# A change to a kernel

A Trainium2 kernel in raw Bass for eight cores. Each change is traced through the code before it is run; then its result is given, and at the end why.

## The inputs

From the reference program:

~~~python
kernel_name = 'mk_rec_standalone_d1_rec_r8_54cc5c'
~~~

The reference program's inputs, by name, type and shape, before any split over the cores:

~~~text
r_emb: float32 [2048, 320]
L0_rec_bn_weight: float32 [320]
L0_rec_bn_bias: float32 [320]
L0_rec_bn_mean: float32 [320]
L0_rec_bn_var: float32 [320]
L0_rec_se_w1: float32 [5, 40]
L0_rec_se_w2: float32 [40, 5]
L0_rec_w_bl: float32 [8, 8]
L0_rec_d_w1: float32 [1024, 12480]
L0_rec_d_b1: float32 [1024]
L0_rec_d_w2: float32 [512, 1024]
L0_rec_d_b2: float32 [512]
L0_rec_d_w3: float32 [1, 512]
L0_rec_d_b3: float32 [1]
~~~

## The kernel

This version passes the check below. Parts that the changes do not touch are left out, as marked.

~~~python
import concourse.bass as bass
from concourse import mybir
CORES = 8
BATCH, FIELDS, EMB = 2048, 40, 8
ROWS = FIELDS * EMB
HID1, HID2, RED = 1024, 512, 5
BN_EPS = 1e-5
P = 128
HALF = P // 2
NB = BATCH // CORES
BTILES = NB // P
BANK = 512
HALVES = HID1 // BANK
GROUP = HALF // EMB
PHASES = 2
ROT = GROUP
KT2 = HID1 // P
PER_BANK = BANK // P
PARTS = 2
LOW_ROW = 32
B2_STEP = 86
BLOCKS = [(0, 1), (2, 3), (4, 4), (1, 3), (3, 2)]
NATURAL = 3
LEFT = [(0, 1), (0, 2), (3, 2), (2, 3)]
SHIFTED = 3
LEFT_RUNS = [(1, 1, 0, 1), (0, 0, 0, 2), (1, 2, 1, 2), (0, 3, 2, 1)]
SPLIT_ROTATION = (0, 1)
CROSS = [(0, 1), (0, 2), (0, 4), (1, 3), (2, 2)]
CROSS_IN_PLACE = [(0, 1), (0, 2), (0, 4), (1, 3), (3, 2)]
def within_tiles():
    mine = [[("step", dl, ((ph, g), (ph, g + 1))) for dl in (1, 2, 3) for g in (0, 2)] + [("four", ph)]
            for ph in range(PHASES)]
    mixed = [("rest",)] + [("step", dl, ((0, 4), (1, 4))) for dl in (1, 2, 3)]
    return [mine[0], mixed + mine[1]]
def feature_tiles():
    tiles = []
    for ph, within in enumerate(within_tiles()):
        for c in range(ROT):
            tiles += [("cross", ph, c, j, blk) for j, blk in (CROSS if c else CROSS_IN_PLACE)]
            share = -(-len(within) // (ROT - c)) if c or ph else 0
            tiles += within[:share]
            within = within[share:]
    return tiles
TILES = feature_tiles()
NT = len(TILES)
BN_COLS, WBL_COLS, MASK_COLS, SE1_COLS = 4 * len(BLOCKS), EMB, P, NATURAL * RED
HEAD = BN_COLS + WBL_COLS + MASK_COLS + SE1_COLS
WARM_UP = 8
FIRST, SECOND, THIRD, STACK = 0, 32, 64, 96
W_RAW = 6
W_RING = 4
P_RING = 4
LEFT_RING = 4
WITHIN_RING = 6
SPLIT = 3
W2_STEP = 76
W2_ROTATION = 6
BN_ORDER = [0, 1, 2, 4, 3]
T_ORDER = [1, 0, 2]
SQUEEZE_AT, EXCITE_AT = 4, 8
def build():
    f32, f32r = mybir.dt.float32, mybir.dt.float32r
    ALU, ACT = mybir.AluOpType, mybir.ActivationFunctionType
    from contextlib import ExitStack
    nc = bass.Bass("TRN2", target_bir_lowering=False)
    def arg(name, shape):
        return nc.dram_tensor(name, shape, f32, kind="ExternalInput").ap()
    x_rows = arg("x_rows", (P, len(BLOCKS), NB))
    head_rows = arg("head_rows", (P, HEAD))
    identity = arg("identity", (P, P))
    se2_cols = arg("se2_cols", (RED, NATURAL * P))
    w1 = arg("w1", (NT, P, HID1))
# ... lines 73 to 77 left out
    out = nc.dram_tensor("out", (BTILES, P, 1), f32, kind="ExternalOutput").ap()
    ctx = ExitStack()
    def sb(name, shape, dt=f32):
        return ctx.enter_context(nc.sbuf_tensor(name, shape, dt))
    def sem(name):
        return ctx.enter_context(nc.semaphore(name))
    wraw = sb("wraw", [P, W_RAW, HID1])
    whi = sb("whi", [P, W_RING, HID1], f32r)
    wlo = sb("wlo", [P, W_RING, HID1], f32r)
    praw = sb("praw", [P, P_RING, NB])
    phi = sb("phi", [P, P_RING, NB], f32r)
    plo = sb("plo", [P, P_RING, NB], f32r)
    v_tab = sb("v_tab", [P, PHASES, len(BLOCKS), NB])
    t_tab = sb("t_tab", [P, PHASES, NATURAL, NB])
    t_twice = sb("t_twice", [P, PHASES, 2, 2, NB])
    left = sb("left", [P, LEFT_RING, SHIFTED, NB])
# ... lines 94 to 104 left out
    head = sb("head", [P, HEAD])
    bn = head[:, 0:BN_COLS].rearrange("p (k n) -> p k n", k=len(BLOCKS))
    wbl = head[:, BN_COLS:BN_COLS + WBL_COLS]
    mask = head[:, BN_COLS + WBL_COLS:HEAD - SE1_COLS]
    se1 = head[:, HEAD - SE1_COLS:HEAD].rearrange("p (k r) -> p k r", k=NATURAL)
    bn_work = sb("bn_work", [P, 6, len(BLOCKS)])
    diag = sb("diag", [P, P])
    idle = sb("idle", [P, BANK], mybir.dt.bfloat16)
    ident = sb("ident", [P, P])
# ... lines 114 to 119 left out
    ones = sb("ones", [P, P], f32r)
    b2_parts = sb("b2_parts", [P, HID2 // PARTS], f32r)
    b2_round = sb("b2_round", [P, HID2 // PARTS], f32r)
    warm = sb("warm", [1, 2])
    bank = ctx.enter_context(nc.psum_tensor("bank", [P, 8, BANK], f32))
    def h1_bank(bt, half):
        return bank[:, HALVES * bt + half, :]
    SMALL = HALVES * BTILES
    SQUEEZE = SMALL + NATURAL
    def turned_bank(half):
        return bank[:, SMALL + half, :]
    def h2_bank(bt, part):
        return h1_bank(0, 0) if bt and part else bank[:, SMALL + HALVES + bt, :]
    y_bank = h1_bank(0, 1)
    def last_columns(bt, part):
        return bt == BTILES - 1 and part == PARTS - 1
    def h2_row(bt):
        return wraw[:, bt, 0:HID2]
    head_in, se_in, ident_in, tail_in, w2_in = (sem(n) for n in ("head_in", "se_in", "ident_in", "tail_in", "w2_in"))
    x_in = [sem(f"x_in{part}") for part in range(2)]
    warm_set, idle_set = sem("warm_set"), sem("idle_set")
    bn_step, bn_root, centred, scaled, diag_ready = (sem(n) for n in ("bn_step", "bn_root", "centred", "scaled", "diag_ready"))
    v_ready = [sem(f"v_ready{blk}") for blk in range(len(BLOCKS))]
    t_psum, t_ready = sem("t_psum"), sem("t_ready")
# ... lines 144 to 147 left out
    left_in = [sem(f"left_in{s}") for s in range(LEFT_RING)]
    within_in = [sem(f"within_in{s}") for s in range(WITHIN_RING)]
    w_in = [sem(f"w_in{s}") for s in range(W_RAW)]
    w_first = sem("w_first")
    products, p_hi, p_lo = sem("products"), sem("p_hi"), sem("p_lo")
    w_hi, w_lo = sem("w_hi"), sem("w_lo")
    tile_done = sem("tile_done")
# ... lines 155 to 158 left out
    b2_cleared, b2_hi, b2_lo = sem("b2_cleared"), sem("b2_hi"), sem("b2_lo")
# ... lines 160 to 166 left out
    rotations = sorted(crosses)
    shifted = [r for r in rotations if r[1]]
    def left_dmas(ph, c):
        return 8 if (ph, c) == SPLIT_ROTATION else 4
    def within_dmas(tile):
        return 4 if tile[0] == "rest" else 8
    def left_slot(ph, c):
        return shifted.index((ph, c)) % LEFT_RING
    def left_count(ph, c):
        at = shifted.index((ph, c))
        return 16 * sum(left_dmas(*r) for r in shifted[at % LEFT_RING:at + 1:LEFT_RING])
    def within_slot(n):
        return withins.index(n) % WITHIN_RING
    def within_count(n):
        at = withins.index(n)
        return 16 * sum(within_dmas(TILES[m]) for m in withins[at % WITHIN_RING:at + 1:WITHIN_RING])
    def rows_of(n):
        return HALF if TILES[n][0] == "rest" else P
    def operands(n):
        tile, rows = TILES[n], rows_of(n)
        if tile[0] == "cross":
            _, ph, c, j, blk = tile
            if n == 0:
                t = bank[:, SMALL, 0:NB]
            elif c == 0:
                t = t_tab[:, ph, 0 if j == 0 else 1, :]
            else:
                t = left[:, left_slot(ph, c), j, :]
            return t, v_tab[:, ph, blk, :]
        return within[0:rows, within_slot(n), 0, :], within[0:rows, within_slot(n), 1, :]
    def group_rows(tab, ph, g, r0, rows):
        p0 = g % 2 * HALF + r0
        return tab[p0:p0 + rows, ph, g // 2, :]
    with ctx, nc.Block() as block:
        @block.sync
        def _(sp):
            def load_right():
                for blk in range(NATURAL, len(BLOCKS)):
                    for h, g in enumerate(BLOCKS[blk]):
                        sp.dma_start(v_tab[h * HALF:(h + 1) * HALF, 1, blk, :],
                                     group_rows(v_tab, 1, g, 0, HALF)).then_inc(right_in, 16)
            def load_twice(ph):
                for copy in range(2):
                    for odd in range(2):
                        sp.dma_start(t_twice[copy * HALF:(copy + 1) * HALF, ph, :, odd, :],
                                     t_tab[odd * HALF:(odd + 1) * HALF, ph, 0:2, :]).then_inc(twice_in[ph], 16)
            def load_left(ph, c):
                slot, signal = left_slot(ph, c), left_in[left_slot(ph, c)]
                at = shifted.index((ph, c))
                if at >= LEFT_RING:
                    sp.wait_ge(products, crosses[shifted[at - LEFT_RING]][-1] + 1)
                for h, g, j, n in sorted(LEFT_RUNS, key=lambda run: run[1] < 2):
                    if (ph, c) == SPLIT_ROTATION:
                        sp.wait_ge(t_ready, T_ORDER.index(g // 2) + 1)
                        runs = [(0, group_rows(t_tab, ph, g, c * EMB, HALF - c * EMB)),
                                (HALF - c * EMB, group_rows(t_tab, ph, g, 0, c * EMB))]
                    else:
                        runs = [(0, t_twice[c * EMB:c * EMB + HALF, ph, g // 2, g % 2, :])]
                    for r0, src in runs:
                        rows = src.shape[0]
                        dst = left[h * HALF + r0:h * HALF + r0 + rows, slot, j:j + n, :]
                        sp.dma_start(dst, src.unsqueeze(1).to_broadcast([rows, n, NB])).then_inc(signal, 16)
            def load_within(n):
                slot, at, tile = within_slot(n), withins.index(n), TILES[n]
                signal = within_in[slot]
                if at >= WITHIN_RING:
                    sp.wait_ge(products, withins[at - WITHIN_RING] + 1)
                def move(side, p0, rows, ph, g, r0):
                    sp.dma_start(within[p0:p0 + rows, slot, side, :],
                                 group_rows((t_tab, v_tab)[side], ph, g, r0, rows)).then_inc(signal, 16)
                if tile[0] == "step":
                    straight = HALF - EMB * tile[1]
# ... lines 239 to 245 left out
                    for q, (ph, g) in enumerate(quarters):
                        move(0, q * HALF // 2, HALF // 2, ph, g, 0)
                        move(1, q * HALF // 2, HALF // 2, ph, g, HALF // 2)
            sp.dma_start(head[:], head_rows).then_inc(head_in, 16)
            sp.dma_start(wraw[:, 0, :], w1[0]).then_inc(w_first, 16)
            sp.dma_start(v_tab[:, 0, 2:, :], x_rows[:, 2:, :]).then_inc(x_in[1], 16)
            sp.dma_start(se2[:], se2_cols).then_inc(se_in, 16)
            load_left(0, 1)
            load_twice(0)
            sp.wait_ge(t_ready, NATURAL)
            sp.wait_ge(v_ready[0], 1)
            sp.wait_ge(v_ready[1], 1)
            sp.wait_ge(v_ready[2], 1)
            load_within(withins[0])
            sp.wait_ge(twice_in[0], 64)
            load_left(0, 2)
            for n, tile in enumerate(TILES):
# ... lines 263 to 265 left out
                elif crosses[tile[1], tile[2]][0] == n:
                    _, ph, c, _, _ = tile
                    if (ph, c) == (1, 1):
                        sp.wait_ge(twice_in[1], 64)
                    if c and (ph, c) > (0, 2):
                        load_left(ph, c)
                    at = rotations.index((ph, c))
                    if (ph, c) == (0, ROT - 2):
                        sp.wait_ge(gated, 2 * NATURAL)
                        load_right()
                        load_twice(1)
                    if (ph, c) == (1, 0):
                        sp.dma_start(ident[:], identity).then_inc(ident_in, 16)
                        sp.dma_start(b1s[:], b1.to_broadcast([P, HID1])).then_inc(tail_in, 16)
                        sp.dma_start(b2s[:], b2.to_broadcast([P, HID2])).then_inc(tail_in, 16)
                        sp.dma_start(w3s[:], w3.to_broadcast([P, HID2])).then_inc(tail_in, 16)
                        sp.dma_start(b3s[:], b3.to_broadcast([P, 1])).then_inc(tail_in, 16)
                    if W2_ROTATION <= at < W2_ROTATION + KT2:
                        k = at - W2_ROTATION
                        sp.dma_start(w2raw[:, k, :], w2[:, k, :]).then_inc(w2_in, 16)
            sp.wait_ge(y_ready, 1)
            sp.dma_start(out.rearrange("b p o -> b (p o)"), y_row[:]).then_inc(out_done, 16)
            sp.wait_ge(out_done, 16)
        @block.gpsimd
        def _(pool):
            nc.gpsimd.memset(ones[:].bitcast(f32), 1.0).then_inc(b2_cleared, 1)
            nc.gpsimd.memset(b2_parts[:].bitcast(f32), 0.0).then_inc(b2_cleared, 1)
            for n in range(1, NT):
                ahead = min(W_RAW, 3 + n // 4)
                if 1 <= n <= 2:
                    pool.wait_ge(x_in[n - 1], 16)
                if n >= ahead:
                    pool.wait_ge(w_lo, n - ahead + 1)
                pool.dma_start(wraw[:, n % W_RAW, :], w1[n]).then_inc(w_in[n % W_RAW], 16)
        @block.scalar
        def _(act):
            def round_w(n):
                if n == 0:
                    act.wait_ge(w_first, 16)
                else:
                    act.wait_ge(w_in[n % W_RAW], 16 * (n // W_RAW + (n % W_RAW > 0)))
                if n >= W_RING:
                    act.wait_ge(tile_done, n - W_RING + 1)
                nc.scalar.activation(whi[:, n % W_RING, :], wraw[:, n % W_RAW, :], ACT.Copy).then_inc(w_hi, 1)
            def round_feature(n):
                act.wait_ge(products, n + 1)
                if n >= P_RING:
                    act.wait_ge(tile_done, n - P_RING + 1)
                rows = rows_of(n)
                nc.scalar.activation(phi[0:rows, n % P_RING, :], praw[0:rows, n % P_RING, :], ACT.Copy).then_inc(p_hi, 1)
            def copy_t(blk):
                act.wait_ge(t_psum, blk + 1)
                nc.scalar.activation(t_tab[:, 0, blk, :], bank[:, SMALL + blk, 0:NB], ACT.Copy).then_inc(t_ready, 1)
            def normalize(blk):
                act.wait_ge(centred, BN_ORDER.index(blk) + 1)
                act.wait_ge(scaled, 1)
                x = v_tab[:, 0, blk, :]
                nc.scalar.activation(x, x, ACT.Identity, scale=bn_work[:, 5, blk:blk + 1],
                                     bias=bn[:, blk, 1:2]).then_inc(v_ready[blk], 1)
            act.dma_start(v_tab[:, 0, 0:2, :], x_rows[:, 0:2, :]).then_inc(x_in[0], 16)
            act.wait_ge(warm_set, 1)
            nc.scalar.activation(warm[:, 1:2], warm[:, 0:1], ACT.Sqrt)
            act.wait_ge(bn_step, 1)
            nc.scalar.activation(bn_work[:, 1, :], bn_work[:, 0, :], ACT.Sqrt).then_inc(bn_root, 1)
            round_w(0)
            copy_t(1)
            normalize(2)
            act.wait_ge(products, 1)
            copy_t(0)
            round_w(1)
            normalize(4)
            round_feature(1)
            copy_t(2)
            normalize(3)
            for n in range(2, NT):
                round_w(n)
                round_feature(n)
                if n == SQUEEZE_AT + 1:
                    act.wait_ge(parts_cleared, 2)
                    act.wait_ge(se_in, 16)
                    for at in (FIRST, SECOND):
                        nc.scalar.activation(se2_parts[at:at + RED, :], se2[:], ACT.Copy).then_inc(squeeze_hi, 1)
                    act.wait_ge(squeeze_done, 1)
                    for at in (FIRST, THIRD):
                        nc.scalar.activation(squeezed_parts[at:at + RED, :], squeezed[:], ACT.Copy).then_inc(squeeze_hi, 1)
                if n == W2_STEP - 1:
                    nc.scalar.activation(warm[:, 1:2], warm[:, 0:1], ACT.Sigmoid)
                if 0 <= n - W2_STEP < KT2:
                    k = n - W2_STEP
                    if k == 0:
                        act.wait_ge(w2_in, 16 * KT2)
                    nc.scalar.activation(w2hi[:, k, :], w2raw[:, k, :], ACT.Copy).then_inc(w2_hi, 1)
                if n == B2_STEP:
                    act.wait_ge(tail_in, 64)
                    act.wait_ge(b2_cleared, 2)
                    for row, dst in ((0, b2_parts), (LOW_ROW, b2_round)):
                        nc.scalar.activation(dst[row:row + 1, :], b2s[row:row + 1, HID2 - HID2 // PARTS:], ACT.Copy).then_inc(b2_hi, 1)
            for bt in range(BTILES):
                for half in range(HALVES):
                    act.wait_ge(h1_turned, HALVES * bt + half + 1)
                    nc.scalar.activation(h1hi[:, bt, half, :], turned_bank(half), ACT.Relu).then_inc(h1_hi, 1)
            act.wait_ge(tail_in, 64)
            act.wait_ge(y_turned, 1)
            nc.scalar.activation(y_row[:], y_bank[0:BTILES, 0:P], ACT.Sigmoid, bias=b3s[0:BTILES, :]).then_inc(y_ready, 1)
        @block.vector
        def _(dve):
            def product(n):
                tile, rows = TILES[n], rows_of(n)
                if tile[0] == "cross":
                    _, ph, c, j, blk = tile
                    if n == 0:
                        dve.wait_ge(t_psum, 1)
                    elif c == 0:
                        if ph == 0:
                            dve.wait_ge(t_ready, 2)
                    else:
                        dve.wait_ge(left_in[left_slot(ph, c)], left_count(ph, c))
                    if ph == 0:
                        dve.wait_ge(v_ready[blk], 1)
                    elif blk >= NATURAL:
                        dve.wait_ge(right_in, 64)
                else:
                    dve.wait_ge(within_in[within_slot(n)], within_count(n))
                if n >= P_RING:
                    dve.wait_ge(p_lo, n - P_RING + 1)
                if tile[0] == "cross" and tile[2] == 0 and tile[3] == 1:
                    if ph == 0:
                        dve.wait_ge(v_ready[len(BLOCKS) - 1], 1)
                    for h in range(2):
                        last = nc.vector.tensor_tensor(praw[h * HALF:(h + 1) * HALF, n % P_RING, :], t_tab[0:HALF, ph, h, :],
                                                       v_tab[0:HALF, ph, NATURAL + h, :], ALU.mult)
                    last.then_inc(products, 1)
                    return
                a, b = operands(n)
                nc.vector.tensor_tensor(praw[0:rows, n % P_RING, :], a, b, ALU.mult).then_inc(products, 1)
            def split_w(n):
                dve.wait_ge(w_hi, n + 1)
                nc.vector.tensor_tensor(wlo[:, n % W_RING, :], wraw[:, n % W_RAW, :], whi[:, n % W_RING, :].bitcast(f32),
                                        ALU.subtract).then_inc(w_lo, 1)
            def split_feature(n):
                rows, slot = rows_of(n), n % P_RING
                dve.wait_ge(p_hi, n + 1)
                dst = phi[HALF:P, slot, :] if rows == HALF else plo[:, slot, :]
                nc.vector.tensor_tensor(dst, praw[0:rows, slot, :], phi[0:rows, slot, :].bitcast(f32),
                                        ALU.subtract).then_inc(p_lo, 1)
            def squeeze():
                dve.wait_ge(squeeze_psum, 1)
                nc.vector.tensor_scalar(squeezed[:], bank[0:RED, SQUEEZE, 0:NB], 1.0 / EMB, 0.0, ALU.mult, ALU.max)\
                    .then_inc(squeeze_done, 1)
            def split_squeeze():
                dve.wait_ge(squeeze_hi, 4)
                nc.vector.tensor_tensor(se2_parts[THIRD:THIRD + RED, :], se2[:], se2_parts[FIRST:FIRST + RED, :].bitcast(f32),
                                        ALU.subtract).then_inc(squeeze_lo, 1)
                nc.vector.tensor_tensor(squeezed_parts[SECOND:SECOND + RED, :], squeezed[:],
                                        squeezed_parts[FIRST:FIRST + RED, :].bitcast(f32), ALU.subtract).then_inc(squeeze_lo, 1)
            def gate(blk):
                dve.wait_ge(gate_psum, blk + 1)
                for tab in (v_tab, t_tab):
                    nc.vector.scalar_tensor_tensor(tab[:, 1, blk, :], bank[:, SMALL + blk, 0:NB], 0.0, tab[:, 0, blk, :],
                                                   ALU.max, ALU.mult).then_inc(gated, 1)
            var_eps, root, inv, sq, corr, scale = (bn_work[:, i, :] for i in range(6))
            nc.vector.memset(idle[:], 0.0).then_inc(idle_set, 1)
            nc.vector.memset(warm[:], 1.0).then_inc(warm_set, 1)
            nc.vector.memset(squeezed_parts[:].bitcast(f32), 0.0).then_inc(parts_cleared, 1)
            nc.vector.memset(se2_parts[:].bitcast(f32), 0.0).then_inc(parts_cleared, 1)
            def centre(blk):
                x = v_tab[:, 0, blk, :]
                nc.vector.tensor_scalar(x, x, bn[:, blk, 2:3], bn[:, blk, 0:1], ALU.subtract, ALU.mult).then_inc(centred, 1)
            def normalize(blk):
                x = v_tab[:, 0, blk, :]
                nc.vector.tensor_scalar(x, x, scale[:, blk:blk + 1], bn[:, blk, 1:2], ALU.mult, ALU.add).then_inc(v_ready[blk], 1)
            dve.wait_ge(head_in, 16)
            nc.vector.tensor_scalar(var_eps, bn[:, :, 3], BN_EPS, None, ALU.add).then_inc(bn_step, 1)
            nc.vector.tensor_tensor(diag[:].rearrange("p (i d) -> p i d", d=EMB),
                                    mask.rearrange("p (i d) -> p i d", d=EMB),
                                    wbl.unsqueeze(1).to_broadcast([P, P // EMB, EMB]), ALU.mult).then_inc(diag_ready, 1)
            dve.wait_ge(bn_root, 1)
            nc.vector.reciprocal(inv, root).then_inc(bn_step, 1)
            dve.wait_ge(bn_step, 2)
            nc.vector.tensor_tensor(sq, inv, var_eps, ALU.mult).then_inc(bn_step, 1)
            dve.wait_ge(bn_step, 3)
            nc.vector.scalar_tensor_tensor(corr, sq, -0.5, inv, ALU.mult, ALU.mult).then_inc(bn_step, 1)
            dve.wait_ge(bn_step, 4)
            nc.vector.scalar_tensor_tensor(scale, corr, 1.5, inv, ALU.add, ALU.mult).then_inc(scaled, 1)
            dve.wait_ge(x_in[0], 16)
            for blk in range(2):
                centre(blk)
                dve.wait_ge(scaled, 1)
                dve.wait_ge(centred, blk + 1)
                normalize(blk)
            dve.wait_ge(v_ready[TILES[0][4]], 1)
            dve.wait_ge(t_psum, 1)
            nc.vector.tensor_tensor(phi[:, 0, :], *operands(0), ALU.mult).then_inc(p_hi, 1)
            product(0)
            dve.wait_ge(products, 1)
            split_feature(0)
            dve.wait_ge(x_in[1], 16)
            centre(2)
            split_w(0)
            centre(4)
            product(1)
            centre(3)
            for n in range(1, NT):
                split_w(n)
                split_feature(n)
                if n < NT - 1:
                    product(n + 1)
                if n == SQUEEZE_AT:
                    squeeze()
# ... lines 475 to 478 left out
                if 0 <= n - W2_STEP < KT2:
                    k = n - W2_STEP
                    dve.wait_ge(w2_hi, k + 1)
                    nc.vector.tensor_tensor(w2lo[:, k, :], w2raw[:, k, :], w2hi[:, k, :].bitcast(f32),
                                            ALU.subtract).then_inc(w2_lo, 1)
                if n == B2_STEP + 1:
                    dve.wait_ge(b2_hi, 2)
                    row = slice(LOW_ROW, LOW_ROW + 1)
                    nc.vector.tensor_tensor(b2_parts[row, :], b2s[row, HID2 - HID2 // PARTS:], b2_round[row, :].bitcast(f32),
                                            ALU.subtract).then_inc(b2_lo, 1)
            dve.wait_ge(tail_in, 64)
            for bt in range(BTILES):
                for half in range(HALVES):
                    cols = slice(half * BANK, (half + 1) * BANK)
                    dve.wait_ge(h1_psum, HALVES * bt + half + 1)
                    nc.vector.tensor_tensor(h1[:, bt, cols], h1_bank(bt, half), b1s[:, cols], ALU.add).then_inc(h1_ready, 1)
                for half in range(HALVES):
                    dve.wait_ge(h1_hi, HALVES * bt + half + 1)
                    nc.vector.scalar_tensor_tensor(h1lo[:, bt, half, :], turned_bank(half), 0.0,
                                                   h1hi[:, bt, half, :].bitcast(f32), ALU.max, ALU.subtract).then_inc(h1_lo, 1)
            for bt in range(BTILES):
                for part in range(PARTS):
# ... lines 501 to 505 left out
                    if not last_columns(bt, part):
                        nc.vector.tensor_tensor(row, total, b2s[:, cols], ALU.add).then_inc(h2_biased, 1)
                        dve.wait_ge(h2_biased, at + 1)
                        total = row
                    nc.vector.scalar_tensor_tensor(row, total, 0.0, w3s[:, cols], ALU.max, ALU.mult,
                                                   accum_out=y[:, bt, part:part + 1]).then_inc(y_sum, 1)
        @block.tensor
        def _(pe):
            def squeeze(blk):
                pe.wait_ge(v_ready[blk], 1)
                rows = HALF if blk == NATURAL - 1 else P
                return nc.tensor.matmul(bank[0:RED, SQUEEZE, 0:NB], se1[0:rows, blk, :], v_tab[0:rows, 0, blk, :],
                                        start=blk == 0, stop=blk == NATURAL - 1)
            def excite():
                pe.wait_ge(squeeze_lo, 2)
                pe.wait_ge(t_ready, NATURAL)
                for blk in range(NATURAL):
                    nc.tensor.matmul(bank[:, SMALL + blk, 0:NB], se2_parts[:, blk * P:(blk + 1) * P], squeezed_parts[:],
                                     start=True, stop=True).then_inc(gate_psum, 1)
            def layer1_first():
                cols = [slice(bt * P, (bt + 1) * P) for bt in range(BTILES)]
                def products(p_part, w_part, start):
                    for bt in range(BTILES):
                        for h in range(HALVES):
                            last = nc.tensor.matmul(h1_bank(bt, h), p_part[:, 0, cols[bt]], w_part[:, 0, h * BANK:(h + 1) * BANK],
                                                    start=start, stop=False)
                    return last
                products(phi, whi, True)
                pe.wait_ge(p_lo, 1)
                products(plo, whi, False)
                pe.wait_ge(w_lo, 1)
                return products(phi, wlo, False)
            def layer1(n, bt):
                slot, ws = n % P_RING, n % W_RING
                cols = slice(bt * P, (bt + 1) * P)
                whole, lo = phi[:, slot, cols], plo[:, slot, cols]
                final = n == NT - 1
                w = [[part[:, ws, h * BANK:(h + 1) * BANK] for h in range(HALVES)] for part in (whi, wlo)]
                if rows_of(n) == HALF:
                    for h in range(HALVES):
                        nc.tensor.matmul(h1_bank(bt, h), whole, w[0][h], start=False, stop=False)
                    for h in range(HALVES):
                        last = nc.tensor.matmul(h1_bank(bt, h), whole, w[1][h], start=False, stop=False)
                    return last
                if final:
                    for h in range(HALVES):
                        nc.tensor.matmul(h1_bank(bt, h), whole, w[0][h], start=False, stop=False)
                        nc.tensor.matmul(h1_bank(bt, h), whole, w[1][h], start=False, stop=False)
                        last = nc.tensor.matmul(h1_bank(bt, h), lo, w[0][h], start=False, stop=True)
                        last.then_inc(h1_psum, 1)
                    return None
                for h in range(HALVES):
                    nc.tensor.matmul(h1_bank(bt, h), whole, w[0][h], start=False, stop=False)
                pe.wait_ge(w_lo, n + 1)
                for h in range(HALVES):
                    nc.tensor.matmul(h1_bank(bt, h), whole, w[1][h], start=False, stop=False)
                pe.wait_ge(p_lo, n + 1)
                for h in range(HALVES):
                    last = nc.tensor.matmul(h1_bank(bt, h), lo, w[0][h], start=False, stop=False)
                return last
            def tile_ready(n):
                pe.wait_ge(w_hi, n + 1)
                pe.wait_ge(p_hi, n + 1)
                if rows_of(n) == HALF or n == NT - 1:
                    pe.wait_ge(w_lo, n + 1)
                    pe.wait_ge(p_lo, n + 1)
            def turn(bt):
                pe.wait_ge(ident_in, 16)
                for half in range(HALVES):
                    pe.wait_ge(h1_ready, HALVES * bt + half + 1)
                    if bt:
                        pe.wait_ge(h1_lo, HALVES * (bt - 1) + half + 1)
                    for q in range(PER_BANK):
                        k = half * PER_BANK + q
                        last = nc.tensor.transpose(turned_bank(half)[:, q * P:(q + 1) * P], h1[:, bt, k * P:(k + 1) * P], ident[:])
                    last.then_inc(h1_turned, 1)
            def layer2(bt, half, part, cols):
                pe.wait_ge(h1_lo, HALVES * bt + half + 1)
                for q in range(PER_BANK):
                    k = half * PER_BANK + q
                    hi, lo = (part[:, bt, half, q * P:(q + 1) * P] for part in (h1hi, h1lo))
                    dst = h2_bank(bt, part)[:, cols]
                    nc.tensor.matmul(dst, hi, w2hi[:, k, cols], start=k == 0 and not last_columns(bt, part), stop=False)
                    nc.tensor.matmul(dst, hi, w2lo[:, k, cols], start=False, stop=False)
                    last = nc.tensor.matmul(dst, lo, w2hi[:, k, cols], start=False, stop=k == KT2 - 1)
                return last
            def turn_sum(part):
                pe.wait_ge(y_sum, PARTS * (BTILES - 1) + part + 1)
                return nc.tensor.matmul(y_bank[0:BTILES, 0:P], y[:, :, part], ident[:], start=part == 0, stop=part == PARTS - 1)
            def project(blk):
                pe.wait_ge(v_ready[blk], 1)
                nc.tensor.matmul(bank[:, SMALL + blk, 0:NB], diag[:], v_tab[:, 0, blk, :], start=True, stop=True).then_inc(t_psum, 1)
            pe.wait_ge(idle_set, 1)
            for _ in range(WARM_UP):
                nc.tensor.matmul(bank[:, SQUEEZE, :], idle[:, 0:P], idle[:], start=True, stop=True)
            pe.wait_ge(diag_ready, 1)
            project(0)
            project(1)
            for n in range(NT - SPLIT):
                tile_ready(n)
# ... lines 606 to 616 left out
            for n in range(NT - SPLIT, NT):
                tile_ready(n)
                layer1(n, 0)
            pe.wait_ge(w2_lo, KT2)
            pe.wait_ge(gated, 2 * NATURAL)
            for n in range(NT - SPLIT, NT):
                if n == NT - 1:
# ... lines 624 to 629 left out
            for part in range(PARTS):
                cols = slice(part * HID2 // PARTS, (part + 1) * HID2 // PARTS)
                if last_columns(1, part):
                    pe.wait_ge(b2_lo, 1)
                    nc.tensor.matmul(h2_bank(1, part)[:, cols], ones[:], b2_parts[:], start=True, stop=False)
                for half in range(HALVES):
                    last = layer2(1, half, part, cols)
                last.then_inc(h2_psum, 1)
            for part in range(PARTS):
                last = turn_sum(part)
# ... lines 640 to 645 left out
    def columns(phase, i, j):
        first = ((0 if phase else len(pair)) + pair[i, j]) * EMB
        return list(range(first, first + EMB))
    order = []
    for tile in TILES:
        rows = []
# ... lines 652 to 656 left out
        elif tile[0] == "step":
# ... lines 658 to 671 left out
def kernel(**inputs):
    import numpy as np
    from concourse.bass_utils import run_bass_kernel_spmd
    def get(name):
        return np.asarray(inputs["L0_rec_" + name])
    def by_block(a):
        groups = a.reshape(-1, HALF, a.shape[1])
        return groups[np.array(BLOCKS)].reshape(len(BLOCKS), P, -1).transpose(1, 0, 2)
    bn = np.stack([get("bn_weight"), get("bn_bias"), get("bn_mean"), get("bn_var")], axis=1)
    field_of = np.arange(P) // EMB
    shared = {
        "head_rows": np.concatenate([by_block(bn).reshape(P, BN_COLS),
                                     np.tile(get("w_bl").T, (P // EMB, 1)),
# ... lines 685 to 701 left out
~~~

## The check

Each version is built for the chip and then run in the instruction-level simulator with its race detector on. The run must end, and the outputs must be finite and agree with the reference within bounds. A version can fail by a data race, a semaphore race, a deadlock, NaN or inf, wrong values, a read of memory that it has not written, or a refusal by the build. The simulator fills memory that was never written with NaN and refuses most reads of bytes that still belong to an earlier tile.

## Change 1, to the kernel above

~~~diff
--- before.py
+++ after.py
@@ -10,6 +10,7 @@
 NB = BATCH // CORES
 BTILES = NB // P
 BANK = 512
+HALF_BANK = BANK // 2
 HALVES = HID1 // BANK
 GROUP = HALF // EMB
 PHASES = 2
@@ -45,7 +46,7 @@
 NT = len(TILES)
 BN_COLS, WBL_COLS, MASK_COLS, SE1_COLS = 4 * len(BLOCKS), EMB, P, NATURAL * RED
 HEAD = BN_COLS + WBL_COLS + MASK_COLS + SE1_COLS
-WARM_UP = 8
+WARM_UP = 6
 FIRST, SECOND, THIRD, STACK = 0, 32, 64, 96
 W_RAW = 6
 W_RING = 4
@@ -56,6 +57,7 @@
 W2_STEP = 76
 W2_ROTATION = 6
 BN_ORDER = [0, 1, 2, 4, 3]
+BY_QUEUE = 2
 T_ORDER = [1, 0, 2]
 SQUEEZE_AT, EXCITE_AT = 4, 8
 def build():
@@ -107,7 +109,7 @@
     wbl = head[:, BN_COLS:BN_COLS + WBL_COLS]
     mask = head[:, BN_COLS + WBL_COLS:HEAD - SE1_COLS]
     se1 = head[:, HEAD - SE1_COLS:HEAD].rearrange("p (k r) -> p k r", k=NATURAL)
-    bn_work = sb("bn_work", [P, 6, len(BLOCKS)])
+    bn_work = sb("bn_work", [P, 7, len(BLOCKS)])
     diag = sb("diag", [P, P])
     idle = sb("idle", [P, BANK], mybir.dt.bfloat16)
     ident = sb("ident", [P, P])
@@ -136,7 +138,8 @@
     def h2_row(bt):
         return wraw[:, bt, 0:HID2]
     head_in, se_in, ident_in, tail_in, w2_in = (sem(n) for n in ("head_in", "se_in", "ident_in", "tail_in", "w2_in"))
-    x_in = [sem(f"x_in{part}") for part in range(2)]
+    x_in = [sem(f"x_in{part}") for part in range(4)]
+    bn_in, left_split = sem("bn_in"), sem("left_split")
     warm_set, idle_set = sem("warm_set"), sem("idle_set")
     bn_step, bn_root, centred, scaled, diag_ready = (sem(n) for n in ("bn_step", "bn_root", "centred", "scaled", "diag_ready"))
     v_ready = [sem(f"v_ready{blk}") for blk in range(len(BLOCKS))]
@@ -148,7 +151,8 @@
     left_in = [sem(f"left_in{s}") for s in range(LEFT_RING)]
     within_in = [sem(f"within_in{s}") for s in range(WITHIN_RING)]
     w_in = [sem(f"w_in{s}") for s in range(W_RAW)]
-    w_first = sem("w_first")
+    w_first = [sem(f"w_first{part}") for part in range(HALVES + 1)]
+    w_half, w_half_lo = sem("w_half"), sem("w_half_lo")
     products, p_hi, p_lo = sem("products"), sem("p_hi"), sem("p_lo")
     w_hi, w_lo = sem("w_hi"), sem("w_lo")
     tile_done = sem("tile_done")
@@ -167,7 +171,7 @@
     rotations = sorted(crosses)
     shifted = [r for r in rotations if r[1]]
     def left_dmas(ph, c):
-        return 8 if (ph, c) == SPLIT_ROTATION else 4
+        return 4
     def within_dmas(tile):
         return 4 if tile[0] == "rest" else 8
     def left_slot(ph, c):
@@ -197,6 +201,8 @@
     def group_rows(tab, ph, g, r0, rows):
         p0 = g % 2 * HALF + r0
         return tab[p0:p0 + rows, ph, g // 2, :]
+    def split_runs(ph, c, g):
+        return [(0, group_rows(t_tab, ph, g, c * EMB, HALF - c * EMB)), (HALF - c * EMB, group_rows(t_tab, ph, g, 0, c * EMB))]
     with ctx, nc.Block() as block:
         @block.sync
         def _(sp):
@@ -206,6 +212,8 @@
                         sp.dma_start(v_tab[h * HALF:(h + 1) * HALF, 1, blk, :],
                                      group_rows(v_tab, 1, g, 0, HALF)).then_inc(right_in, 16)
             def load_twice(ph):
+                if ph == 0:
+                    sp.wait_ge(t_ready, 2)
                 for copy in range(2):
                     for odd in range(2):
                         sp.dma_start(t_twice[copy * HALF:(copy + 1) * HALF, ph, :, odd, :],
@@ -217,9 +225,10 @@
                     sp.wait_ge(products, crosses[shifted[at - LEFT_RING]][-1] + 1)
                 for h, g, j, n in sorted(LEFT_RUNS, key=lambda run: run[1] < 2):
                     if (ph, c) == SPLIT_ROTATION:
-                        sp.wait_ge(t_ready, T_ORDER.index(g // 2) + 1)
-                        runs = [(0, group_rows(t_tab, ph, g, c * EMB, HALF - c * EMB)),
-                                (HALF - c * EMB, group_rows(t_tab, ph, g, 0, c * EMB))]
+                        if g // 2 != T_ORDER[0]:
+                            continue
+                        sp.wait_ge(t_ready, 1)
+                        runs = split_runs(ph, c, g)
                     else:
                         runs = [(0, t_twice[c * EMB:c * EMB + HALF, ph, g // 2, g % 2, :])]
                     for r0, src in runs:
@@ -246,9 +255,12 @@
                     for q, (ph, g) in enumerate(quarters):
                         move(0, q * HALF // 2, HALF // 2, ph, g, 0)
                         move(1, q * HALF // 2, HALF // 2, ph, g, HALF // 2)
-            sp.dma_start(head[:], head_rows).then_inc(head_in, 16)
-            sp.dma_start(wraw[:, 0, :], w1[0]).then_inc(w_first, 16)
-            sp.dma_start(v_tab[:, 0, 2:, :], x_rows[:, 2:, :]).then_inc(x_in[1], 16)
+            sp.dma_start(head[:, 0:BN_COLS], head_rows[:, 0:BN_COLS]).then_inc(bn_in, 16)
+            sp.dma_start(v_tab[:, 0, 0, :], x_rows[:, 0, :]).then_inc(x_in[0], 16)
+            sp.dma_start(head[:, BN_COLS:], head_rows[:, BN_COLS:]).then_inc(head_in, 16)
+            for blk in range(1, NATURAL):
+                sp.dma_start(v_tab[:, 0, blk, :], x_rows[:, blk, :]).then_inc(x_in[blk], 16)
+            sp.dma_start(v_tab[:, 0, NATURAL:, :], x_rows[:, NATURAL:, :]).then_inc(x_in[NATURAL], 16)
             sp.dma_start(se2[:], se2_cols).then_inc(se_in, 16)
             load_left(0, 1)
             load_twice(0)
@@ -288,22 +300,38 @@
             sp.wait_ge(out_done, 16)
         @block.gpsimd
         def _(pool):
-            nc.gpsimd.memset(ones[:].bitcast(f32), 1.0).then_inc(b2_cleared, 1)
-            nc.gpsimd.memset(b2_parts[:].bitcast(f32), 0.0).then_inc(b2_cleared, 1)
-            for n in range(1, NT):
-                ahead = min(W_RAW, 3 + n // 4)
-                if 1 <= n <= 2:
-                    pool.wait_ge(x_in[n - 1], 16)
-                if n >= ahead:
-                    pool.wait_ge(w_lo, n - ahead + 1)
+            def load_split_left():
+                ph, c = SPLIT_ROTATION
+                pool.wait_ge(t_ready, 2)
+                for h, g, j, n in LEFT_RUNS:
+                    if g // 2 == T_ORDER[1]:
+                        for r0, src in split_runs(ph, c, g):
+                            rows = src.shape[0]
+                            dst = left[h * HALF + r0:h * HALF + r0 + rows, left_slot(ph, c), j:j + n, :]
+                            pool.dma_start(dst, src.unsqueeze(1).to_broadcast([rows, n, NB])).then_inc(left_split, 16)
+            for n in range(BY_QUEUE, NT):
+                ahead = min(W_RAW, 4 + n // 12)
+                if n == BY_QUEUE:
+                    pool.wait_ge(x_in[1], 16)
+                if n == BY_QUEUE + 1:
+                    pool.wait_ge(x_in[NATURAL], 16)
+                if n == ahead:
+                    load_split_left()
+                if n == ahead:
+                    pool.wait_ge(w_half_lo, HALVES)
+                if n > ahead:
+                    pool.wait_ge(w_lo, n - ahead)
                 pool.dma_start(wraw[:, n % W_RAW, :], w1[n]).then_inc(w_in[n % W_RAW], 16)
+                if n == 2 * W_RAW:
+                    nc.gpsimd.memset(ones[:].bitcast(f32), 1.0).then_inc(b2_cleared, 1)
+                    nc.gpsimd.memset(b2_parts[:].bitcast(f32), 0.0).then_inc(b2_cleared, 1)
         @block.scalar
         def _(act):
             def round_w(n):
-                if n == 0:
-                    act.wait_ge(w_first, 16)
+                if n == 1:
+                    act.wait_ge(w_first[HALVES], 16)
                 else:
-                    act.wait_ge(w_in[n % W_RAW], 16 * (n // W_RAW + (n % W_RAW > 0)))
+                    act.wait_ge(w_in[n % W_RAW], 16 * (n // W_RAW + (n % W_RAW >= BY_QUEUE)))
                 if n >= W_RING:
                     act.wait_ge(tile_done, n - W_RING + 1)
                 nc.scalar.activation(whi[:, n % W_RING, :], wraw[:, n % W_RAW, :], ACT.Copy).then_inc(w_hi, 1)
@@ -316,27 +344,33 @@
             def copy_t(blk):
                 act.wait_ge(t_psum, blk + 1)
                 nc.scalar.activation(t_tab[:, 0, blk, :], bank[:, SMALL + blk, 0:NB], ACT.Copy).then_inc(t_ready, 1)
-            def normalize(blk):
-                act.wait_ge(centred, BN_ORDER.index(blk) + 1)
-                act.wait_ge(scaled, 1)
+            def centre(blk):
                 x = v_tab[:, 0, blk, :]
-                nc.scalar.activation(x, x, ACT.Identity, scale=bn_work[:, 5, blk:blk + 1],
-                                     bias=bn[:, blk, 1:2]).then_inc(v_ready[blk], 1)
-            act.dma_start(v_tab[:, 0, 0:2, :], x_rows[:, 0:2, :]).then_inc(x_in[0], 16)
+                nc.scalar.activation(x, x, ACT.Identity, scale=-1.0, bias=bn[:, blk, 2:3]).then_inc(centred, 1)
+            for h in range(HALVES):
+                cols = slice(h * BANK, (h + 1) * BANK)
+                act.dma_start(wraw[:, 0, cols], w1[0][:, cols]).then_inc(w_first[h], 16)
+            act.dma_start(wraw[:, 1, :], w1[1]).then_inc(w_first[HALVES], 16)
             act.wait_ge(warm_set, 1)
             nc.scalar.activation(warm[:, 1:2], warm[:, 0:1], ACT.Sqrt)
             act.wait_ge(bn_step, 1)
             nc.scalar.activation(bn_work[:, 1, :], bn_work[:, 0, :], ACT.Sqrt).then_inc(bn_root, 1)
-            round_w(0)
+            for blk in range(NATURAL):
+                act.wait_ge(x_in[blk], 16)
+                centre(blk)
+            for h in range(HALVES):
+                cols = slice(h * BANK, (h + 1) * BANK)
+                act.wait_ge(w_first[h], 16)
+                nc.scalar.activation(whi[:, 0, cols], wraw[:, 0, cols], ACT.Copy).then_inc(w_half, 1)
             copy_t(1)
-            normalize(2)
             act.wait_ge(products, 1)
             copy_t(0)
             round_w(1)
-            normalize(4)
+            act.wait_ge(x_in[NATURAL], 16)
+            centre(4)
             round_feature(1)
             copy_t(2)
-            normalize(3)
+            centre(3)
             for n in range(2, NT):
                 round_w(n)
                 round_feature(n)
@@ -380,6 +414,8 @@
                             dve.wait_ge(t_ready, 2)
                     else:
                         dve.wait_ge(left_in[left_slot(ph, c)], left_count(ph, c))
+                        if (ph, c) == SPLIT_ROTATION:
+                            dve.wait_ge(left_split, 64)
                     if ph == 0:
                         dve.wait_ge(v_ready[blk], 1)
                     elif blk >= NATURAL:
@@ -398,8 +434,14 @@
                     return
                 a, b = operands(n)
                 nc.vector.tensor_tensor(praw[0:rows, n % P_RING, :], a, b, ALU.mult).then_inc(products, 1)
+            def split_first():
+                for h in range(HALVES):
+                    cols = slice(h * BANK, (h + 1) * BANK)
+                    dve.wait_ge(w_half, h + 1)
+                    last = nc.vector.tensor_tensor(wlo[:, 0, cols], wraw[:, 0, cols], whi[:, 0, cols].bitcast(f32), ALU.subtract)
+                    last.then_inc(w_half_lo, 1)
             def split_w(n):
-                dve.wait_ge(w_hi, n + 1)
+                dve.wait_ge(w_hi, n)
                 nc.vector.tensor_tensor(wlo[:, n % W_RING, :], wraw[:, n % W_RAW, :], whi[:, n % W_RING, :].bitcast(f32),
                                         ALU.subtract).then_inc(w_lo, 1)
             def split_feature(n):
@@ -423,35 +465,32 @@
                 for tab in (v_tab, t_tab):
                     nc.vector.scalar_tensor_tensor(tab[:, 1, blk, :], bank[:, SMALL + blk, 0:NB], 0.0, tab[:, 0, blk, :],
                                                    ALU.max, ALU.mult).then_inc(gated, 1)
-            var_eps, root, inv, sq, corr, scale = (bn_work[:, i, :] for i in range(6))
+            var_eps, root, inv, sq, corr, scale, inv_weight = (bn_work[:, i, :] for i in range(7))
             nc.vector.memset(idle[:], 0.0).then_inc(idle_set, 1)
             nc.vector.memset(warm[:], 1.0).then_inc(warm_set, 1)
             nc.vector.memset(squeezed_parts[:].bitcast(f32), 0.0).then_inc(parts_cleared, 1)
             nc.vector.memset(se2_parts[:].bitcast(f32), 0.0).then_inc(parts_cleared, 1)
-            def centre(blk):
-                x = v_tab[:, 0, blk, :]
-                nc.vector.tensor_scalar(x, x, bn[:, blk, 2:3], bn[:, blk, 0:1], ALU.subtract, ALU.mult).then_inc(centred, 1)
             def normalize(blk):
                 x = v_tab[:, 0, blk, :]
+                dve.wait_ge(centred, BN_ORDER.index(blk) + 1)
                 nc.vector.tensor_scalar(x, x, scale[:, blk:blk + 1], bn[:, blk, 1:2], ALU.mult, ALU.add).then_inc(v_ready[blk], 1)
-            dve.wait_ge(head_in, 16)
+            dve.wait_ge(bn_in, 16)
             nc.vector.tensor_scalar(var_eps, bn[:, :, 3], BN_EPS, None, ALU.add).then_inc(bn_step, 1)
-            nc.vector.tensor_tensor(diag[:].rearrange("p (i d) -> p i d", d=EMB),
-                                    mask.rearrange("p (i d) -> p i d", d=EMB),
-                                    wbl.unsqueeze(1).to_broadcast([P, P // EMB, EMB]), ALU.mult).then_inc(diag_ready, 1)
             dve.wait_ge(bn_root, 1)
             nc.vector.reciprocal(inv, root).then_inc(bn_step, 1)
             dve.wait_ge(bn_step, 2)
             nc.vector.tensor_tensor(sq, inv, var_eps, ALU.mult).then_inc(bn_step, 1)
+            nc.vector.scalar_tensor_tensor(inv_weight, inv, -1.0, bn[:, :, 0], ALU.mult, ALU.mult).then_inc(bn_step, 1)
             dve.wait_ge(bn_step, 3)
             nc.vector.scalar_tensor_tensor(corr, sq, -0.5, inv, ALU.mult, ALU.mult).then_inc(bn_step, 1)
-            dve.wait_ge(bn_step, 4)
-            nc.vector.scalar_tensor_tensor(scale, corr, 1.5, inv, ALU.add, ALU.mult).then_inc(scaled, 1)
-            dve.wait_ge(x_in[0], 16)
-            for blk in range(2):
-                centre(blk)
-                dve.wait_ge(scaled, 1)
-                dve.wait_ge(centred, blk + 1)
+            dve.wait_ge(bn_step, 5)
+            nc.vector.scalar_tensor_tensor(scale, corr, 1.5, inv_weight, ALU.add, ALU.mult).then_inc(scaled, 1)
+            dve.wait_ge(head_in, 16)
+            nc.vector.tensor_tensor(diag[:].rearrange("p (i d) -> p i d", d=EMB),
+                                    mask.rearrange("p (i d) -> p i d", d=EMB),
+                                    wbl.unsqueeze(1).to_broadcast([P, P // EMB, EMB]), ALU.mult).then_inc(diag_ready, 1)
+            dve.wait_ge(scaled, 1)
+            for blk in range(NATURAL):
                 normalize(blk)
             dve.wait_ge(v_ready[TILES[0][4]], 1)
             dve.wait_ge(t_psum, 1)
@@ -459,15 +498,13 @@
             product(0)
             dve.wait_ge(products, 1)
             split_feature(0)
-            dve.wait_ge(x_in[1], 16)
-            centre(2)
-            split_w(0)
-            centre(4)
+            split_first()
             product(1)
-            centre(3)
             for n in range(1, NT):
                 split_w(n)
                 split_feature(n)
+                if n <= 2:
+                    normalize(BN_ORDER[NATURAL + n - 1])
                 if n < NT - 1:
                     product(n + 1)
                 if n == SQUEEZE_AT:
@@ -524,17 +561,18 @@
                                      start=True, stop=True).then_inc(gate_psum, 1)
             def layer1_first():
                 cols = [slice(bt * P, (bt + 1) * P) for bt in range(BTILES)]
-                def products(p_part, w_part, start):
-                    for bt in range(BTILES):
-                        for h in range(HALVES):
+                def products(p_part, w_part, start, ready=None):
+                    for h in range(HALVES):
+                        if ready:
+                            pe.wait_ge(ready, h + 1)
+                        for bt in range(BTILES):
                             last = nc.tensor.matmul(h1_bank(bt, h), p_part[:, 0, cols[bt]], w_part[:, 0, h * BANK:(h + 1) * BANK],
                                                     start=start, stop=False)
                     return last
-                products(phi, whi, True)
+                products(phi, whi, True, w_half)
                 pe.wait_ge(p_lo, 1)
                 products(plo, whi, False)
-                pe.wait_ge(w_lo, 1)
-                return products(phi, wlo, False)
+                return products(phi, wlo, False, w_half_lo)
             def layer1(n, bt):
                 slot, ws = n % P_RING, n % W_RING
                 cols = slice(bt * P, (bt + 1) * P)
@@ -556,7 +594,7 @@
                     return None
                 for h in range(HALVES):
                     nc.tensor.matmul(h1_bank(bt, h), whole, w[0][h], start=False, stop=False)
-                pe.wait_ge(w_lo, n + 1)
+                pe.wait_ge(w_lo, n)
                 for h in range(HALVES):
                     nc.tensor.matmul(h1_bank(bt, h), whole, w[1][h], start=False, stop=False)
                 pe.wait_ge(p_lo, n + 1)
@@ -564,10 +602,11 @@
                     last = nc.tensor.matmul(h1_bank(bt, h), lo, w[0][h], start=False, stop=False)
                 return last
             def tile_ready(n):
-                pe.wait_ge(w_hi, n + 1)
                 pe.wait_ge(p_hi, n + 1)
+                if n:
+                    pe.wait_ge(w_hi, n)
                 if rows_of(n) == HALF or n == NT - 1:
-                    pe.wait_ge(w_lo, n + 1)
+                    pe.wait_ge(w_lo, n)
                     pe.wait_ge(p_lo, n + 1)
             def turn(bt):
                 pe.wait_ge(ident_in, 16)
@@ -596,9 +635,19 @@
                 pe.wait_ge(v_ready[blk], 1)
                 nc.tensor.matmul(bank[:, SMALL + blk, 0:NB], diag[:], v_tab[:, 0, blk, :], start=True, stop=True).then_inc(t_psum, 1)
             pe.wait_ge(idle_set, 1)
-            for _ in range(WARM_UP):
-                nc.tensor.matmul(bank[:, SQUEEZE, :], idle[:, 0:P], idle[:], start=True, stop=True)
+            def keep_busy(times, cols=BANK):
+                for _ in range(times):
+                    nc.tensor.matmul(bank[:, SQUEEZE, 0:cols], idle[:, 0:P], idle[:, 0:cols], start=True, stop=True)
+            keep_busy(WARM_UP)
+            pe.wait_ge(bn_root, 1)
+            keep_busy(1)
+            for step in (2, 3, 5):
+                pe.wait_ge(bn_step, step)
+                keep_busy(1, HALF_BANK)
+            pe.wait_ge(scaled, 1)
+            keep_busy(1, HALF_BANK)
             pe.wait_ge(diag_ready, 1)
+            keep_busy(1, HALF_BANK)
             project(0)
             project(1)
             for n in range(NT - SPLIT):
~~~

### Trace

1. Hunks in order.
 - Constants: HALF_BANK = 256, WARM_UP 6, BY_QUEUE = 2. bn_work gets a seventh row.
 - Semaphores: x_in becomes four. New ones are bn_in, left_split, w_first[0..2], w_half and w_half_lo.
 - left_dmas is always 4. split_runs is new. load_twice(0) waits t_ready 2. load_left(0,1) skips block 0.
 - SP splits the head and x loads.
 - Pool loads w1 from n=2, loads part of `left`, and runs its memsets at n=12.
 - ACT loads w1[0] in halves and w1[1], centres all blocks, and rounds tile 0 by halves.
 - DVE normalizes all blocks, uses a new scale, and splits tile 0 by halves. w_hi and w_lo counts drop by one.
 - PE changes loop order in layer1_first, shifts its counts, and adds idle matmuls in bank 7.

2. Batch-norm arithmetic: does the sign survive? ACT `centre` gives -x + mean. `inv_weight` = -inv·weight, and scale = (corr + 1.5)·inv_weight, where corr = -0.5·inv²·var_eps. Then (mean-x)·(-w·inv·(1.5-0.5·inv²·var_eps)) + bias equals the old result up to rounding. Columns 0 to 3 are weight, bias, mean and var by the `np.stack` line, so indices 0, 1, 2 and 3 fit.

3. bn_step counts: var_eps 1, reciprocal 2, sq 3, inv_weight 4, corr 5. All five are VectorE increments, and its queue is strict FIFO by the Trainium skill, so 3 means sq. corr waits 3, having already waited 2 for inv. scale waits 5, covering both corr and inv_weight. The page's same-engine read hazard is met by these waits. inv_weight's own input inv is covered by wait 2. PE only observes 2, 3 and 5.

4. Who supplies bn to each reader? DVE waits `bn_in, 16`. ACT's `bias=bn[:, blk, 2:3]` has no bn_in wait, but ACT waited `bn_step, 1`, incremented by an instruction issued after DVE's bn_in wait. mask and wbl follow `dve.wait_ge(head_in, 16)`. PE's se1 read follows v_ready, incremented by normalize, itself after head_in. bn_work's seven rows are unpacked with range(7), and every row is written before use; row 1 comes from ACT under bn_root. The growth is 20 bytes per partition.

5. v_tab ownership. SP writes blocks 0, 1 and 2 under x_in[0..2], and blocks 3 and 4 under x_in[3]. ACT waits x_in[blk] for 0 to 2 and x_in[3] before centre(4); centre(3) comes later. centred reaches 1, 2, 3, then 4 for block 4 and 5 for block 3, matching BN_ORDER [0,1,2,4,3]. DVE waits index+1 and `scaled`, so the in-place write is ordered. The removed DVE x_in waits are replaced by this chain.

6. Does DVE wait on its own later normalize? The first tiles have blk 1, 2, 4, 3, 2. product(0) and product(1) need 1 and 2, already normalized. At n=1, `normalize(BN_ORDER[3])` is block 4, before product(2). At n=2 it is block 3, before product(3), whose special branch waits v_ready[3] and v_ready[4]. Nothing is behind its waiter.

7. Start-up cycle between engines. ACT centres 0 to 2, rounds both halves, then copy_t(1) wants t_psum 2. PE's projects want diag_ready and v_ready 0 and 1; DVE needs only centred, scaled and head_in. DVE then does phi, product(0) and split_feature(0) (p_hi 1 is its own earlier increment), and split_first on w_half 2, already issued. product(1) wants t_ready 2, from copy_t(1) and copy_t(0); copy_t(0) waits products 1, which is past. round_feature(1) gets products 2. copy_t(2) wants the third project, in the omitted part of PE's tile loop; layer1_first before it needs w_half 2, p_lo 1 and w_half_lo 2, all from steps already reachable. DVE at n=1 needs w_hi 1, p_hi 2 and centred 4: ACT issues all without a reverse wait. n=2 needs w_hi 2, p_hi 3 and centred 5; ACT's round_feature(2) needs products 3 from DVE's n=1. No cycle appears in the printed lines.

8. Weight counts. round_w(0) no longer runs, so round_w(n) leaves w_hi = n; split_w(n) waits n and leaves w_lo = n. tile_ready and layer1 wait n; tile 0 uses w_half and w_half_lo. For n=97, w_lo 97 is the last increment. ACT's w_in for slots 0 and 1: n=6 gives 1 and n=12 gives 2; slot 2 gives 1 at n=2 and 2 at n=8. Tile 1 waits w_first[2]. These match the Pool loads starting at 2. w_hi, w_lo and tile_done in unseen lines are untouched.

9. wraw reuse. ahead is 4 for n<12, 5 for n<24, then 6. `n == ahead` holds only at n=4. n=6 writes slot 0: it waits w_lo 2, and w_half_lo 2 was seen at n=4. n=7 waits w_lo 3, past tile 1. n=24 waits 18, exactly tile 18 in slot 0. A split implies the rounding was done, so ACT reads are ordered too, and each slot's earlier w_in was consumed: no two DMAs share one count in flight.

10. whi and wlo rings. ACT n=4 waits tile_done 1; PE's tile 0 finishes after w_half_lo 2, so DVE's split_first reads are done. wlo slot 0 is rewritten by split_w(4) after w_hi 4, which followed tile_done 1.

11. `left` for rotation (0,1). SP handles runs with g//2 = 1: g=2 and g=3, two pieces each, 4·16 = 64 on left_in[0], after t_ready 1, which is copy_t(1). Pool handles g=1 and g=0: 4 DMAs, 64 on left_split, after t_ready 2. Together the four runs cover h=0 with j 0..2 and h=1 with j 0..2; pieces of 56 and 8 rows. DVE waits both. The loop variable n in load_split_left is local. Later counts on slot 0 are 64 each, since other rotations issue four. Reuse of slot 0 waits products of rotation (0,1), after left_split. Dtypes agree, so Pool's DMA is plain.

12. load_twice(0) reads blocks 0 and 1 of t_tab; it formerly followed load_left's t_ready 2 and now has its own `sp.wait_ge(t_ready, 2)`. That closes the removed order.

13. PSUM. keep_busy writes bank 4+3 = 7, with idle set first; every call precedes project and the squeeze matmuls, on the same engine. Outputs of 256 or 512 columns fit one bank. layer1_first reordered: each h1 bank still gets its start=True matmul first, with one group per bank. DVE reads bank 4 and ACT copies it only after products 1, so no collision.

14. Moved memsets: ones and b2_parts are cleared at Pool n=12. ACT waits b2_cleared 2 at tile 86; PE reads ones after b2_lo, which follows. Pool touches SBUF only.

15. Operand legality: Identity with immediate scale and a [P,1] bias; tensor_scalar with two fp32 pointer scalars; scalar_tensor_tensor on [P,5] views. All SBUF, all starting at partition 0.

16. Weighing: no fault survives. The riskiest new access is the Pool refill of wraw under the shifted counts, closed by `pool.wait_ge(w_lo, n - ahead)` with ahead at most 6. Next is the split `left` load, closed by `dve.wait_ge(left_split, 64)`. The forecast is a pass, with residual doubt in omitted tail lines.

Verdict before the run: it passes the check (chance of passing: 90 in 100).

### Result

The version passed the check. It also gave the right result on a Trainium2 chip.

## Why change 1 passed

A near version failed with a data race:

~~~text
RaceCondition: Single-core race (core 0)
READ(t_tab) without proper synchronization with prior op WRITE(t_tab) which is Activation instruction #12, but this READ is only synchronized with Activation instructions through #11. The current op is SDMA packets on HWDGE queue of SP (qSPDynamicHW) engines 0,1,2,3,4,5,6,7,8,9,10,11,12,13,14,15 (#11 on engine 0).
Prior Instruction I-532 : ACT Activation out=[dt.float32@t_tab_set:[[1536, 128], [1, 256]]] in=[dt.float32@bank_set+2048:[[4096, 128], [1, 256]], 0, 1, 0] func=ActivationFunctionType.Copy  update:S[t_ready]++1
[cut]
~~~

From that version to this one:

~~~diff
--- before.py
+++ after.py
@@ -213,4 +213,6 @@
                                      group_rows(v_tab, 1, g, 0, HALF)).then_inc(right_in, 16)
             def load_twice(ph):
+                if ph == 0:
+                    sp.wait_ge(t_ready, 2)
                 for copy in range(2):
                     for odd in range(2):
@@ -316,6 +318,8 @@
                 if n == ahead:
                     load_split_left()
-                if n >= ahead:
-                    pool.wait_ge(w_lo, n - ahead) if n > ahead else pool.wait_ge(w_half_lo, HALVES)
+                if n == ahead:
+                    pool.wait_ge(w_half_lo, HALVES)
+                if n > ahead:
+                    pool.wait_ge(w_lo, n - ahead)
                 pool.dma_start(wraw[:, n % W_RAW, :], w1[n]).then_inc(w_in[n % W_RAW], 16)
                 if n == 2 * W_RAW:
~~~

The place where the change could most easily break is `load_twice(0)`. It reads `t_tab` blocks 0 and 1 through `0:2`. ACT runs `copy_t(1)` first and `copy_t(0)` second, so `t_ready` 1 covers block 1 only. In the earlier kernel `load_left(0, 1)` also handled the g=1 and g=0 runs on SP and waited `t_ready` 2, which covered the later `load_twice(0)`. The change moves those runs to Pool, so SP's preceding wait is only `sp.wait_ge(t_ready, 1)`. The new `sp.wait_ge(t_ready, 2)` under `if ph == 0:` restores the order.

The near version lacks that line. Its message names an ACT Copy from `bank_set+2048`, which is 4 × 512 and so bank SMALL + 0, updating `t_ready`: this is `copy_t(0)`. The SP read was ordered only through Activation #11. Counting ACT's three DMA starts gives `copy_t(1)` as #11 and `copy_t(0)` as #12, which fits. The reading DMA is one of `load_twice(0)`: before `sp.wait_ge(t_ready, NATURAL)` the only other SP reads of `t_tab` are those of `load_left(0, 1)`, which take block 1 only.

The deciding rule comes from code and message: with no barrier between, a DMA needs a wait that covers every write by another engine that it reads. The other hunk only rewrites a conditional into two `if` statements with the same waits.

The trace in hindsight. The forecast was right. Step 12 decided it: it found that the old `t_ready` 2 had come from `load_left` and that `load_twice` now has its own wait. Recounting agrees: 98 tiles, so w_lo ends at 97; n=24 waits 18; each of `left_in` and `left_split` reaches 64 for rotation (0,1). Step 16 names the `wraw` refill as riskiest, while the near version broke at step 12's place. Step 7 rested on the omitted third project and tile loop, and step 8 on unseen users of `tile_done`; the pass settles these for the simulator, and the chip result was right as well.

To carry over. When DMAs are moved from one queue to another, check which semaphore waits left with them and whether later DMAs on the old queue relied on those waits. Where copies run out of block order, check that the count covers every block read.
